# A change to a kernel

A Trainium2 kernel in raw Bass. Each change is traced through the code before it is run; then its result is given, and at the end why.

## The inputs

From the reference program:

~~~python
kernel_name = 'mk_gps_d1_gnn_r8_b9fd58'
~~~

The reference program's inputs, by name, type and shape:

~~~text
x: float32 [1250, 512]
src: int32 [20000]
dst: int32 [20000]
edge_attr_8: float32 [20000, 8]
L0_gnn_Wq: float32 [512, 512]
L0_gnn_bq: float32 [512]
L0_gnn_Wk: float32 [512, 512]
L0_gnn_bk: float32 [512]
L0_gnn_Wv: float32 [512, 512]
L0_gnn_bv: float32 [512]
L0_gnn_Wo: float32 [512, 512]
L0_gnn_bo: float32 [512]
L0_mix_w_qkv: float32 [1536, 512]
L0_mix_w_out: float32 [512, 512]
L0_mix_gamma: float32 [512]
L0_ffn_Wg: float32 [512, 8]
L0_ffn_W1: float32 [8, 512, 1024]
L0_ffn_b1: float32 [8, 1024]
L0_ffn_W2: float32 [8, 1024, 512]
L0_ffn_b2: float32 [8, 512]
~~~

## The kernel

This version passes the check below. Parts that the changes do not touch are left out, as marked.

~~~python
import numpy as np
import concourse.bass as bass
from concourse import mybir
from contextlib import ExitStack
F32, BF16, I32 = mybir.dt.float32, mybir.dt.bfloat16, mybir.dt.int32
F32R = mybir.dt.float32r
ALU, ACT, AX = mybir.AluOpType, mybir.ActivationFunctionType, mybir.AxisListType
P = 128
N, D = 1250, 512
HEADS, DK = 8, 64
E = 20000
NT = (N + P - 1) // P
NPAD = NT * P
LAST = N - (NT - 1) * P
KC = D // P
EPS = 1e-5
EP = 125
ET = E // EP
EG = 4
GROUPS = ET // EG
# ... lines 21 to 26 stand in the diff
ROWS = N + E // S
RT = (ROWS + P - 1) // P
MG = (RT + 3) // 4
REC = 2 + HEADS
BIG = 1e30
NOBODY = 1e6
NONODE = 4096.0
YW = DK + 1
NE, HID = 8, 1024
HC = HID // P
TOPK = 2
XT = (TOPK * N + NE * (P - 1) + NE) // P
# ... lines 39 to 41 left out
class Steps:
    def __init__(self, eng, sem):
        self.eng, self.sem, self.done, self.base, self.k = eng, sem, 0, None, 0
    def link(self, ins):
        ins.then_inc(self.sem, 1)
        self.k += 1
        self.eng.wait_ge(self.sem, self.k + (self.done if self.base is None else self.base))
# ... lines 49 to 56 left out
def gps_layer(nc, x, src, dst, edge_attr, Wq, bq, Wk, bk, Wv, bv, Wo, bo, w_qkv, w_out, gamma,
              Wg, W1, b1, W2, b2, out):
    ctx = ExitStack()
    with ctx:
        base = ((nc.sbuf_base + 63) // 64) * 64
        def at(name, kb, shape, dt=F32):
            return place(name, shape, dt, base + int(kb * KB))
# ... lines 64 to 67 left out
        def sem(name):
            return ctx.enter_context(nc.semaphore(name))
# ... lines 70 to 85 left out
        bias_q = at("bias_q", 6, [P, D])
        bias_k = at("bias_k", 8, [P, D])
        bias_v = at("bias_v", 10, [P, D])
# ... lines 89 to 94 left out
        before = at("before", 97, [P, 2, EG, P], BF16)
# ... lines 96 to 104 left out
        onehot_loT = at("onehot_loT", 128, [P, ET, P], BF16)
        onehot_hi = at("onehot_hi", 168, [P, ET, NT], BF16)
# ... lines 107 to 109 left out
        first_b = at("first_b", 191.5, [P, ET, 2, NT], BF16)
# ... lines 111 to 114 left out
        parts = at("parts", 174, [P, ET, 2])
# ... lines 116 to 128 left out
        XNT = at("XNT", 36, [P, KC, NPAD])
        Wqkv = at("Wqkv", 56, [P, 3, KC, D])
        send = [at(f"send{j}", 80 + 2 * j, [P, D]) for j in range(2)]
        xn = [at(f"xn{j}", 84 + 2 * j, [P, D]) for j in range(2)]
        XNs = at("XNs", 88, [P, KC, P])
        raw = at("raw", 56, [P, 12, D])
# ... lines 135 to 156 left out
        table = at("table", 6, [P, RT, S, REC])
        YR = at("YR", 44, [P, RT, HEADS, YW])
# ... lines 159 to 161 left out
        logit = at("logit", 145.125, [P, KVB, S, HEADS])
        prob = at("prob", 145.625, [P, KVB, S, HEADS])
        rowmax = at("rowmax", 143.5625, [P, RT, HEADS])
        rowfloor = at("rowfloor", 146.125, [P, HEADS])
# ... lines 166 to 173 stand in the diff
        Y = at("Y", 176, [P, NT + 1, HEADS, YW])
        yden = at("yden", 202, [P, NT, HEADS])
# ... lines 176 to 179 left out
        hn = at("hn", 72, [P, NT, D])
# ... lines 181 to 190 left out
        pos_i = at("pos_i", 193.75, [P, TOPK, NT], I32)
# ... lines 192 to 202 left out
        W1_s = at("W1_s", 124, [P, 2, 2, KC * HID], F32R)
        W2_s = at("W2_s", 60, [P, 2, 2, HC * D], F32R)
# ... lines 205 to 209 left out
        back = at("back", 36, [P, 4, D])
        psum = ctx.enter_context(nc.psum_tensor("psum", [P, 8, 512], F32))
        bank = [psum[:, i, :] for i in range(8)]
        def bf(b):
            return bank[b][:, 0:256].bitcast(BF16)
        sent_h = nc.dram_tensor("tokens_by_expert", [XT * P, D], F32, kind="Internal").ap()
        got_y = nc.dram_tensor("expert_rows", [XT * P, D], F32, kind="Internal").ap()
        q_dram = nc.dram_tensor("q_rows", [NPAD, D], F32, kind="Internal").ap()
        x_dram = nc.dram_tensor("residual", [NPAD, D], F32, kind="Internal").ap()
        kv_dram = nc.dram_tensor("kv_rows", [NPAD, 2 * D], F32, kind="Internal").ap()
        table_d = nc.dram_tensor("sorted_edges", [RT * P * S, REC], F32, kind="Internal").ap()
        names = """consts edges_in pad_ready x_in empty_ready empty_out onehot_lo_ready loT_psum loT_ready
            same_psum before_ready counts_psum counts_ready first_ready rowcount_ready prefix_psum
            found_psum places_ready staged dve gp xn_ready tr_psum tr_done unit_psum send_ready
# ... lines 224 to 234 stand in the diff
        gath = [sem(f"gathered{j}") for j in range(KVB)]
        sent = [sem(f"sent{j}") for j in range(2)]
        hrow_in = [sem(f"hrow_in{j}") for j in range(2)]
        y_out = [sem(f"y_out{j}") for j in range(2)]
# ... lines 239 to 245 stand in the diff
            assert GROUPS == TURN * NT
            for g in range(TURN):
                step(g, 0, g, max(0, 2 - g), 0)
            with eng.Fori(1, NT - 1) as n:
# ... lines 250 to 256 left out
        def _(sp):
# ... lines 258 to 261 left out
            sp.dma_start(src_i[0:EP, :], src.rearrange("(p t) -> p t", t=ET)).then_inc(q.edges_in, 16)
            sp.dma_start(dst_i[0:EP, :], dst.rearrange("(p t) -> p t", t=ET)).then_inc(q.edges_in, 16)
            sp.dma_start(att[0:EP, :], edge_attr.rearrange("(p t) h -> p (t h)", t=ET)).then_inc(q.edges_in, 16)
            for i, w in enumerate((Wq, Wk, Wv)):
                sp.dma_start(Wqkv[:, i, :, :], w.rearrange("(k p) d -> p k d", p=P)).then_inc(wts["wqkv"], 16)
            def row(to, b, arrived):
                sp.dma_start(to[:, :], b.rearrange("(a d) -> a d", a=1).broadcast_to([P, D])).then_inc(arrived, 16)
            for t, b in ((bias_q, bq), (bias_k, bk), (bias_v, bv), (bias_o, bo)):
                row(t, b, wts["bias"])
            sp.wait_ge(q.empty_ready, 1)
            sp.dma_start(table_d.rearrange("(p r) c -> p (r c)", p=P), empty[:, :, :]).then_inc(q.empty_out, 16)
            sp.wait_ge(q.zero_ready, 1)
# ... lines 274 to 286 stand in the diff
                sp.wait_ge(scat[j], 16 * (ET // 2))
            sp.dma_start(table[:, :, :, :], table_d.rearrange("(t p s) c -> p t (s c)", p=P, s=S)
                         .rearrange("p t (s c) -> p t s c", s=S)).then_inc(wts["table"], 16)
            for i in range(NT):
                sp.wait_ge(q.x_done, i + 1)
# ... lines 292 to 295 left out
            sp.dma_start(Wo_s[:, :, :], Wo.rearrange("(k p) d -> p k d", p=P)).then_inc(wts["wo"], 16)
            def load_up(e):
                sp.dma_start(W1_s[:, (e + 1) % 2, 1, :].bitcast(F32).rearrange("p (k h) -> p k h", k=KC),
                             W1[e, :, :].rearrange("(k p) h -> p k h", p=P)).then_inc(w1_in[e % 2], 16)
            def load_down(e):
                sp.dma_start(W2_s[:, (e + 1) % 2, 1, :].bitcast(F32).rearrange("p (k d) -> p k d", k=HC),
                             W2[e, :, :].rearrange("(k p) d -> p k d", p=P)).then_inc(w2_in[e % 2], 16)
# ... lines 303 to 310 left out
            sp.dma_start(Wg_s[:, :, :], Wg.rearrange("(k p) e -> p k e", p=P)).then_inc(wts["wg"], 16)
            sp.wait_ge(q.owners_ready, 1)
            for e in range(2):
                load_bias(b2_s, b2, e, b2_in)
            sp.wait_ge(q.tokens_sent, 16 * NT * TOPK)
            load_down(1)
            for e in range(2, NE):
                last = sp.value_load(tile_end_i[0:1, e - 2:e - 1], min_val=1, max_val=XT)
                sp.wait_ge(q.hid_psum, last)
                load_up(e)
                sp.wait_ge(q.hid_biased, last)
                load_bias(b1_s, b1, e, b1_in)
                sp.wait_ge(q.ye_psum, last)
                load_down(e)
                sp.wait_ge(q.ye_ready, last + 2)
                load_bias(b2_s, b2, e, b2_in)
            for i in range(NT):
                sp.wait_ge(q.combined, TOPK * (i + 1))
# ... lines 329 to 331 left out
        def _(gp):
# ... lines 333 to 361 left out
            gp.memset(empty[:, :, 2:REC], -BIG).then_inc(q.empty_ready, 1)
            gp.wait_ge(q.places_ready, 1)
            gp.wait_ge(q.empty_out, 16)
            def scatter(n, b, left):
# ... lines 366 to 369 left out
                gp.tensor_copy(stage_r[b][:, :, :], records[:, bass.ds(n * SG, SG), :]).then_inc(q.staged, 1)
                gp.wait_ge(q.staged, n + 1)
                apart(gp)
                for j in range(SG):
                    gp.indirect_dma_start(table_d, bass.IndirectOffsetOnAxis(ap=stage_i[b][0:EP, j:j + 1], axis=0),
                                          stage_r[b][0:EP, j, :], None,
                                          bounds_check=RT * P * S - 1, oob_is_err=False).then_inc(scat[b], 16)
# ... lines 377 to 385 left out
                gp.wait_ge(q.kv_zero, b + 1)
# ... lines 387 to 394 stand in the diff
                gp.wait_ge(q.idx_ready, t + 1)
                apart(gp)
                gp.indirect_dma_start(QG[b][:, :], None, q_dram,
                                      bass.IndirectOffsetOnAxis(ap=idx[b][:, S:S + 1], axis=0),
                                      bounds_check=N - 1, oob_is_err=False).then_inc(gath[b], 16)
                for s in range(S):
                    gp.indirect_dma_start(KV[b][:, s, :], None, kv_dram,
                                          bass.IndirectOffsetOnAxis(ap=idx[b][:, s:s + 1], axis=0),
                                          bounds_check=N - 1, oob_is_err=False).then_inc(gath[b], 16)
# ... lines 404 to 408 left out
            with gp.Fori(0, (RT - KVB) // KVB) as n:
# ... lines 410 to 412 left out
                    gather(n * KVB + u + KVB, u)
# ... lines 414 to 450 stand in the diff
                    gp.wait_ge(q.combined, m - 3)
                gp.indirect_dma_start(back[:, m % 4, :], None, got_y, bass.IndirectOffsetOnAxis(ap=pos_i[:, k, i:i + 1], axis=0),
                                      bounds_check=XT * P - 1, oob_is_err=False).then_inc(back_in[m % 4], 16)
        @block.scalar
        def _(act):
            act.wait_ge(q.consts, 1)
            act.wait_ge(q.var_ready, 1)
            act.activation(rstd[:, :], mv[:, :, 1], ACT.Sqrt, bias=eps_c[:, :]).then_inc(q.std_ready, 1)
            def transposed(g, to):
                act.wait_ge(q.tr_psum, g + 1)
                act.copy(to, bank[g % 2][:, :].rearrange("p (a b) -> p a b", a=KC)).then_inc(q.tr_done, 1)
            for i in range(NT):
                transposed(i, XNT[:, :, i * P:(i + 1) * P])
            act.wait_ge(q.tr_done, NT)
            act.copy(XNs[:, :, :], XNT[:, :, 0:P]).then_inc(q.xs_ready, 1)
            def sort_act(g, n, u, first, last):
                if not last:
                    act.wait_ge(q.loT_psum, g + 1)
# ... lines 469 to 475 stand in the diff
                    act.wait_ge(q.counts_psum, g - 1)
                    apart(act)
                    bk = bank[4 + u % 2]
                    act.copy(count[:, bass.ds((g - 2) * EG, EG), :], bk[:, 0:EG * NT].rearrange("p (a b) -> p a b", a=EG))
                    act.copy(within[:, bass.ds((g - 2) * EG, EG), :],
# ... lines 481 to 488 stand in the diff
            for g in range(12):
                transposed(NT + 4 + g, mixT[:, :, g * P:(g + 1) * P])
            for i in range(NT):
                act.wait_ge(q.q_sub, i + 1)
                act.activation(qs[i % 2][:, :], qs[i % 2][:, :], ACT.Exp).then_inc(q.q_exp, 1)
                if i >= 1:
                    act.wait_ge(q.qt_psum, i)
                    act.copy(QT[:, :, (i - 1) * P:i * P], bank[(i - 1) % 2][:, :].rearrange("p (a b) -> p a b", a=KC)).then_inc(q.qt_done, 1)
            act.wait_ge(q.qt_psum, NT)
            act.copy(QT[:, :, (NT - 1) * P:NPAD], bank[(NT - 1) % 2][:, :].rearrange("p (a b) -> p a b", a=KC)).then_inc(q.qt_done, 1)
# ... lines 499 to 503 left out
            for i in range(NT):
                act.wait_ge(q.ke_psum, i + 1)
                act.copy(KE[0:rows_of(i), i, :], bank[i % 2][0:rows_of(i), :]).then_inc(q.ke_done, 1)
            for i in range(NT):
                act.wait_ge(q.mixvar_ready, i + 1)
                act.activation(rstd[:, i:i + 1], mv[:, i, 1:2], ACT.Sqrt, bias=eps_c[:, :]).then_inc(q.mixstd_ready, 1)
            act.wait_ge(q.x_done, NT)
# ... lines 511 to 520 left out
            def copy_rows(t, b):
                act.wait_ge(q.y_psum, t + 1)
                apart(act)
                act.copy(YR[:, bass.ds(t, 1), :, 0:DK],
                         bank[b][:, :].rearrange("p (a h d) -> p a h d", a=1, h=HEADS)).then_inc(q.y_copied, 1)
            exp_rows(0, 0)
            with act.Fori(0, RT // KVB) as n:
# ... lines 528 to 530 left out
            copy_rows(RT - 1, (RT - 1) % KVB)
            for g in range(MG):
# ... lines 533 to 538 stand in the diff
                act.wait_ge(q.yt_psum, i + 1)
                act.copy(YT[:, :, i * P:(i + 1) * P], bank[i % 2][:, :].rearrange("p (a b) -> p a b", a=KC)).then_inc(q.yt_done, 1)
            act.wait_ge(q.var_ready, 2)
            act.activation(rstd[:, :], mv[:, :, 1], ACT.Sqrt, bias=eps_c[:, :]).then_inc(q.std_ready, 1)
            for i in range(NT):
                act.wait_ge(q.ht_psum, i + 1)
                act.copy(HT[:, :, i * P:(i + 1) * P], bank[i % 2][:, :].rearrange("p (a b) -> p a b", a=KC)).then_inc(q.ht_done, 1)
# ... lines 546 to 555 left out
            def tokens_high(i, b, more=True):
# ... lines 557 to 560 left out
                act.copy(hTt[:, b, 0, :, :], bank[0][:, :].rearrange("p (a b) -> p a b", a=KC)).then_inc(q.th_high, 1)
            def hidden(i, b):
# ... lines 563 to 565 left out
                act.copy(hidT[:, 0, :, :], psum[:, 3:5, :].rearrange("p a (c n) -> p (a c) n", c=4)).then_inc(q.hidT_high, 1)
            act.wait_ge(q.tokens_sent, 16 * NT * TOPK)
# ... lines 568 to 584 left out
        def _(pe):
# ... lines 586 to 596 left out
            pe.wait_ge(wts["wqkv"], 48)
            def sort_pe(g, n, u, first, last):
                if not last:
                    pe.wait_ge(q.onehot_lo_ready, g + 1)
                    for c in range(EG):
                        mm = nc.tensor.transpose(bf(u % 2)[:, c * P:(c + 1) * P], onehot_lo[:, u, c, :], identb[:, :])
                    mm.then_inc(q.loT_psum, 1)
# ... lines 604 to 612 stand in the diff
                    if not isinstance(g, int) or g >= 4:
                        pe.wait_ge(q.counts_ready, g - 3)
# ... lines 615 to 655 stand in the diff
                if u >= 2:
                    pe.wait_ge(q.lin_done, u - 1)
                for c in range(KC):
                    mm = nc.tensor.matmul(bank[2 + u % 2][:, :], XNT[:, c, i * P:(i + 1) * P], w_of(c), start=c == 0, stop=c == KC - 1)
# ... lines 660 to 709 left out
            pe.wait_ge(q.x_done, NT)
# ... lines 711 to 723 left out
            pe.wait_ge(q.nodes_ready, 1)
            pe.wait_ge(q.y_copied, RT + KVB)
# ... lines 726 to 732 stand in the diff
                for t in ts:
                    mm = nc.tensor.transpose(bank[2 + g % 2][0:HEADS, (t % 4) * P:(t % 4 + 1) * P], nodes8[:, t, :], ident[:, :])
                mm.then_inc(q.lt_psum, 1)
            pe.wait_ge(q.m_scan, 1)
# ... lines 737 to 755 stand in the diff
                if i >= 2:
                    pe.wait_ge(q.yt_done, i - 1)
# ... lines 758 to 760 left out
            pe.wait_ge(wts["wo"], 16)
# ... lines 762 to 768 left out
            for i in range(NT):
                pe.wait_ge(q.h_ready, i + 1)
                if i >= 2:
                    pe.wait_ge(q.ht_done, i - 1)
                for c in range(KC):
                    mm = nc.tensor.transpose(bank[i % 2][:, c * P:(c + 1) * P], hn[:, i, c * P:(c + 1) * P], ident[:, :])
                mm.then_inc(q.ht_psum, 1)
            pe.wait_ge(wts["wg"], 16)
            pe.wait_ge(q.wo_done, NT)
            pe.wait_ge(q.ht_done, NT)
# ... lines 779 to 782 left out
            pe.wait_ge(q.both_ready, 1)
            nc.tensor.matmul(bank[3][:, 0:NT * NE], low_f[:, :], both[:, :, :].rearrange("p t e -> p (t e)"), start=True, stop=True)
            nc.tensor.matmul(bank[4][:, 0:NT * NE], ones_f[:, :], both[:, :, :].rearrange("p t e -> p (t e)"), start=True, stop=True).then_inc(q.ranks_psum, 1)
            pe.wait_ge(q.owners_ready, 1)
# ... lines 787 to 842 left out
        def _(dve):
# ... lines 844 to 854 left out
            for i in range(NT):
                if i >= 2:
                    dve.wait_ge(q.tr_psum, i - 1)
                V_.tensor_scalar(xn[i % 2][:, :], X[:, i, :], mv[:, i, 0:1], rstd[:, i:i + 1], ALU.subtract, ALU.mult).then_inc(q.xn_ready, 1)
# ... lines 859 to 864 left out
            v.link(V_.tensor_tensor(onehot_hi[:, :, :], iota10[:, :].unsqueeze(1).broadcast_to([P, ET, NT]),
                                    hi_b[:, :].unsqueeze(2).broadcast_to([P, ET, NT]), ALU.is_equal))
            V_.tensor_copy(records[:, :, 0], dst_i[:, :])
# ... lines 868 to 877 stand in the diff
                        dve.wait_ge(q.counts_psum, g - 3)
                    V_.tensor_tensor(onehot_lo[:, u, :, :], iotab[:, :].unsqueeze(1).broadcast_to([P, EG, P]),
                                     lo_b[:, bass.ds(g * EG, EG)].unsqueeze(2).broadcast_to([P, EG, P]), ALU.is_equal).then_inc(q.onehot_lo_ready, 1)
                if not first:
                    dve.wait_ge(q.same_psum, g - 1)
                    if not isinstance(g, int) or g >= 4:
# ... lines 884 to 890 stand in the diff
            dve.wait_ge(q.counts_ready, ET // EG)
# ... lines 892 to 895 left out
            v.link(V_.tensor_scalar(deg[:, :], upto[:, ET - 1, :], float(S - 1), None, ALU.add))
            v.link(V_.tensor_copy(deg_i[:, :], deg[:, :]))
# ... lines 898 to 903 stand in the diff
            v.link(V_.tensor_copy(tot[:, :], bank[3][:, NT:2 * NT]))
            v.link(V_.tensor_tensor_scan(blk0[:, :], tot[:, :], zeros_r[:, 0:NT], 0.0, ALU.add, ALU.add))
            v.link(V_.tensor_tensor(blk0[:, :], blk0[:, :], tot[:, :], ALU.subtract))
            v.link(V_.tensor_tensor(start4[:, :], rows_in[:, :], blk0[:, :], ALU.add))
# ... lines 908 to 918 stand in the diff
                v.enter(n, 4)
                for b in range(2):
                    g = n * 2 + b
                    dve.wait_ge(q.found_psum, g + 1)
                    v.link(V_.tensor_tensor(found[:, :, :, :], bank[6 + b][:, 0:LG * 2 * NT].rearrange("p (a b c) -> p a b c", a=LG, b=2),
                                            onehot_hi[:, bass.ds(g * LG, LG), :].unsqueeze(2).broadcast_to([P, LG, 2, NT]), ALU.mult))
                    v.link(V_.tensor_reduce(parts[:, bass.ds(g * LG, LG), :], found[:, :, :, :], AX.X, ALU.add))
                    dve.nop().then_inc(q.parts_ready, 1)
            v.leave(ET // LG // 2)
            dve.wait_ge(q.parts_ready, ET // LG)
            v.link(V_.scalar_tensor_tensor(place_f[:, :], parts[:, :, 0], 256.0, parts[:, :, 1], ALU.mult, ALU.add))
            v.link(V_.tensor_tensor(place_f[:, :], place_f[:, :], ranks[:, :], ALU.add))
# ... lines 931 to 936 stand in the diff
            v.link(V_.tensor_scalar(block_f[:, :], block_f[:, :], -1.0, None, ALU.add))
            v.link(V_.tensor_scalar(nodebase[:, :], block_f[:, :], float(P), None, ALU.mult))
            v.link(V_.tensor_copy(block_i[:, :], block_f[:, :]))
            def q_finish(i):
                dve.wait_ge(q.q_exp, i + 1)
                t = qs[i % 2][:, :].rearrange("p (h d) -> p h d", h=HEADS)
# ... lines 943 to 945 left out
                V_.tensor_tensor(t, t, qrec[:, :].unsqueeze(2).broadcast_to([P, HEADS, DK]), ALU.mult).then_inc(q.q_ready, 1)
# ... lines 947 to 977 left out
            for c in range(KC):
                dve.wait_ge(q.m_psum, c + 1)
                V_.tensor_scalar(Mx[:, c, :], bank[4 + c % 2][:, :], krec[:, c:c + 1], None, ALU.mult).then_inc(q.m_ready, 1)
            dve.wait_ge(wts["gamma"], 16)
            def mix_finish(i):
# ... lines 983 to 985 left out
                V_.tensor_scalar(m, bank[2 + i % 3][:, :], mv[:, i, 0:1], rstd[:, i:i + 1], ALU.subtract, ALU.mult).then_inc(q.mix_copied, 1)
                dve.wait_ge(q.mix_copied, i + 1)
                v.link(V_.tensor_tensor(m, m, gamma_b[:, :], ALU.mult))
                V_.tensor_tensor(X[:, i, :], X[:, i, :], m, ALU.add).then_inc(q.x_done, 1)
                dve.wait_ge(q.x_done, i + 1)
# ... lines 991 to 998 left out
            dve.wait_ge(wts["table"], 16)
# ... lines 1000 to 1003 left out
            def logits(t, b):
# ... lines 1005 to 1011 left out
                V_.tensor_tensor(lg, lg, rowfloor[:, :].unsqueeze(1).broadcast_to([P, S, HEADS]), ALU.subtract).then_inc(q.logit_ready, 1)
            def weigh(t, b):
                dve.wait_ge(q.prob_ready, t + 1)
                p, val = prob[:, b, :, :], KV[b][:, :, D:2 * D].rearrange("p s (h d) -> p s h d", h=HEADS)
                V_.tensor_tensor(val[:, 0:SD], val[:, 0:SD], p[:, 0:SD].unsqueeze(3).broadcast_to([P, SD, HEADS, DK]), ALU.mult).then_inc(q.pv_ready, 1)
# ... lines 1017 to 1029 left out
            dve.wait_ge(q.den_ready, RT)
            v.link(V_.tensor_copy(nodes8[:, :, :], table[:, :, 0, 1:2].broadcast_to([P, RT, HEADS])))
# ... lines 1032 to 1047 stand in the diff
            dve.wait_ge(q.m_back, 1)
            v.link(V_.tensor_scalar(Mrow[:, :, :], bank[4][:, 0:RT * HEADS].rearrange("p (t h) -> p t h", h=HEADS), -BIG / 10, None, ALU.max))
            V_.tensor_tensor(rowmax[:, :, :], rowmax[:, :, :], Mrow[:, :, :], ALU.subtract).then_inc(q.w_ready, 1)
            v.link(V_.memset(Y[:, :, :, :], 0.0))
            dve.wait_ge(q.w_exp, 1)
            dve.nop().then_inc(q.merged, 2)
            def node_onehot(t, j):
                V_.tensor_scalar(onehot_n[:, j, :], iota256[:, :], node_off[:, bass.ds(t, 1)], None, ALU.is_equal).then_inc(q.onehot_n_ready, 1)
# ... lines 1056 to 1077 left out
            for i in range(NT):
                V_.tensor_tensor(YN[:, i, :].rearrange("p (h d) -> p h d", h=HEADS), Y[:, i, :, 0:DK],
                                 yden[:, i, :].unsqueeze(2).broadcast_to([P, HEADS, DK]), ALU.mult).then_inc(q.yn_ready, 1)
# ... lines 1081 to 1091 left out
            for i in range(NT):
                V_.tensor_scalar(hn[:, i, :], X[:, i, :], mv[:, i, 0:1], rstd[:, i:i + 1], ALU.subtract, ALU.mult).then_inc(q.h_ready, 1)
# ... lines 1094 to 1116 left out
            V_.tensor_tensor(both[:, :, :], both[:, :, :], over(valid), ALU.mult).then_inc(q.both_ready, 1)
            v.link(V_.tensor_tensor(picked[:, :, :, :], pick[:, :, :, :], rp[:, :, :].unsqueeze(1).broadcast_to([P, TOPK, NT, NE]), ALU.mult))
            v.link(V_.tensor_reduce(gate[:, :, :], picked[:, :, :, :], AX.X, ALU.add))
            dve.wait_ge(q.ranks_psum, 1)
# ... lines 1121 to 1144 left out
            v.link(V_.tensor_scalar(owner_f[:, :], owner_f[:, :], NE - 1.0, None, ALU.min))
            v.link(V_.tensor_copy(owner_i[:, :], owner_f[:, :]))
            v.link(V_.tensor_scalar(owner_slot[:, :], owner_i[:, :], 1, None, ALU.bitwise_and))
            v.link(V_.tensor_scalar(owner_slot[:, :], owner_slot[:, :], 0, None, ALU.is_equal))
# ... lines 1149 to 1154 stand in the diff
                V_.tensor_tensor(hTt[:, b, 1, :, :], bank[0][:, :].rearrange("p (a b) -> p a b", a=KC), hTt[:, b, 0, :, :].bitcast(F32),
                                 ALU.subtract).then_inc(q.th_ready, 1)
            def hidden_bias(i, b):
                slot = dve.value_load(owner_slot[0:1, bass.ds(i, 1)], min_val=0, max_val=1)
                dve.wait_ge(q.hid_psum, i + 1)
                V_.tensor_tensor(hid[:, b, :], psum[:, 1:3, :].rearrange("p a n -> p (a n)"),
                                 b1_s[:, bass.ds(slot, 1), :].rearrange("p a n -> p (a n)"), ALU.add).then_inc(q.hid_biased, 1)
# ... lines 1162 to 1194 left out
            for m in range(NT * TOPK):
# ... lines 1196 to 1198 left out
                if k:
                    dve.wait_ge(q.combined, m)
                V_.scalar_tensor_tensor(X[0:r, i, :], back[0:r, m % 4, :], gate[0:r, k, i:i + 1], X[0:r, i, :],
                                        ALU.mult, ALU.add).then_inc(q.combined, 1)
# ... lines 1203 to 1220 left out
~~~

## The check

Each version is built for the chip and then run in the instruction-level simulator with its race detector on. The run must end, and the outputs must be finite and agree with the reference within bounds. A version can fail by a data race, a semaphore race, a deadlock, NaN or inf, wrong values, a read of memory that it has not written, or a refusal by the build. The simulator fills memory that was never written with NaN and refuses most reads of bytes that still belong to an earlier tile.

## Change 1, to the kernel above

~~~diff
--- before.py
+++ after.py
@@ -21,6 +21,7 @@
 TURN = 4
 KVB = 4
 SD = 2
+VA = 5
 SG = 10
 LG = 16
 S = 4
@@ -166,8 +167,8 @@
         idx = [at(f"idx{b}", 13.6875 + 0.03125 * b, [P, S + 1], I32) for b in range(KVB)]
         nodes8 = at("nodes8", 202, [P, RT, HEADS])
         LT = at("LT", 148, [HEADS, RT * P])
-        seg = at("seg", 173.25, [HEADS, RT * P + 1])
-        nodes_c = at("nodes_c", 198.4375, [HEADS, 4 * P + 1])
+        seg = at("seg", 172.75, [HEADS, RT * P + 1])
+        nodes_c = [at(f"nodes_c{j}", 197.375 + 2.125 * j, [HEADS, 4 * P + 1]) for j in range(2)]
         node_off = at("node_off", 205.5, [P, RT])
         Mrow = at("Mrow", 202, [P, RT, HEADS])
         onehot_n = at("onehot_n", 148, [P, 4, 2 * P])
@@ -224,11 +225,11 @@
             kt_psum kmax_ready kt_exp ke_psum ke_done q_sub q_exp q_ready qt_psum qt_done ctx_psum
             ctx_ready m_psum m_ready mix_psum mix_copied mixvar_ready mixstd_ready var_ready
             std_ready kv_zero idx_ready pv_act logit_ready prob_ready pv_ready y_psum y_copied lt_psum
-            lt_done nodes_ready seg_chunk m_back m_scan w_ready w_exp onehot_n_ready yr_scaled
+            lt_done nodes_ready seg_chunk seg_scaled nodes_in m_back m_scan w_ready w_exp onehot_n_ready yr_scaled
             merge_psum merged yn_ready yt_psum yt_done wo_psum wo_done x_away x_back xs_ready
             lin_psum lin_done zero_ready zero_out den_ready parts_ready weights_split th_high hidT_high tokens_sent
             th_psum th_ready hid_psum hid_biased hid_ready hidT_psum hidT_ready ye_psum ye_ready
-            owners_ready both_ready ranks_psum combined back_zero x_done h_ready ht_psum ht_done
+            owners_ready both_ready ranks_psum combined  x_done h_ready ht_psum ht_done
             r_psum r_ready r_exp out_done records_ready act_passed pool_passed""".split()
         q = {n: sem(n) for n in names}
         scat = [sem(f"scattered{j}") for j in range(2)]
@@ -239,7 +240,7 @@
         w1_in, w2_in, b1_in, b2_in, cast = (
             [sem(f"{n}{j}") for j in range(2)] for n in ("w1_in", "w2_in", "b1_in", "b2_in", "high_parts"))
         back_in = [sem(f"back_in{j}") for j in range(4)]
-        wts = {n: sem("in_" + n) for n in ("wqkv", "raw", "rawo", "bias", "gamma", "table", "wo", "wg")}
+        wts = {n: sem("in_" + n) for n in ("wqkv", "raw", "raw2", "rawo", "bias", "gamma", "table", "wo", "wg")}
         q = type("Semaphores", (), q)
         block = ctx.enter_context(nc.Block())
         def in_turns(eng, step):
@@ -274,13 +275,16 @@
             sp.dma_start(sent_h.rearrange("(t p) d -> p t d", p=P), zero_rows[:, :].unsqueeze(1).broadcast_to([P, XT, D])).then_inc(q.zero_out, 16)
             sp.wait_ge(q.empty_out, 16)
             sp.dma_start(raw_o[:, :, :], w_out.rearrange("(g p) d -> p g d", p=P)).then_inc(wts["rawo"], 16)
+            q_rows, kv_rows = (d.rearrange("(t p) d -> p t d", p=P) for d in (q_dram, kv_dram))
             with sp.Fori(0, NT) as n:
-                for u in range(3):
-                    rows = (q_dram if u == 0 else kv_dram).rearrange("(t p) d -> p t d", p=P)[:, bass.ds(n, 1), :] \
-                        .rearrange("p a d -> p (a d)")
-                    sp.wait_ge(q.send_ready, n * 3 + u + 1)
-                    sp.dma_start(rows if u == 0 else rows[:, (u - 1) * D:u * D], send[u % 2][:, :]).then_inc(sent[u % 2], 16)
-            sp.dma_start(raw[:, :, :], w_qkv.rearrange("(g p) d -> p g d", p=P)).then_inc(wts["raw"], 16)
+                for u, rows in enumerate((q_rows, kv_rows[:, :, 0:D])):
+                    sp.wait_ge(q.send_ready, n * 2 + u + 1)
+                    sp.dma_start(rows[:, bass.ds(n, 1), :].rearrange("p a d -> p (a d)"), send[u][:, :]).then_inc(sent[u], 16)
+            sp.dma_start(raw[:, 0:8, :], w_qkv[0:8 * P, :].rearrange("(g p) d -> p g d", p=P)).then_inc(wts["raw"], 16)
+            for i in range(NT):
+                sp.wait_ge(q.send_ready, 2 * NT + i + 1)
+                sp.dma_start(kv_rows[:, i, D:2 * D], send[i % 2][:, :]).then_inc(sent[i % 2], 16)
+            sp.dma_start(raw[:, 8:12, :], w_qkv[8 * P:12 * P, :].rearrange("(g p) d -> p g d", p=P)).then_inc(wts["raw2"], 16)
             sp.wait_ge(q.places_ready, 1)
             row(gamma_b, gamma, wts["gamma"])
             for j in range(2):
@@ -387,8 +391,8 @@
             for b in range(KVB - 1):
                 clear(b)
             gp.wait_ge(wts["table"], 16)
-            gp.wait_ge(sent[0], 16 * 2 * NT)
-            gp.wait_ge(sent[1], 16 * NT)
+            for j in range(2):
+                gp.wait_ge(sent[j], 16 * 3 * NT // 2)
             def gather(t, b):
                 gp.tensor_copy(idx[b][:, 0:S], table[:, bass.ds(t, 1), :, 0].rearrange("p a s -> p (a s)"))
                 gp.tensor_copy(idx[b][:, S:S + 1], table[:, bass.ds(t, 1), 0, 1]).then_inc(q.idx_ready, 1)
@@ -414,37 +418,41 @@
             for t in range(RT // KVB * KVB, RT):
                 gp.wait_ge(q.y_psum, t - KVB + 1)
                 gather(t, t % KVB)
+            for g in range(MG):
+                gp.wait_ge(q.seg_chunk, g + 1)
+                a = seg[:, 4 * P * g:min(4 * P * g + 4 * P, RT * P)]
+                gp.tensor_scalar(a, a, -BIG, None, ALU.mult).then_inc(q.seg_scaled, 1)
             gp.wait_ge(q.w_exp, 1)
             with gp.Fori(0, RT) as t:
                 y = YR[:, bass.ds(t, 1), :, :].rearrange("p a h d -> p (a h) d")
                 gp.tensor_tensor(y, y, rowmax[:, bass.ds(t, 1), :].rearrange("p a h -> p (a h)").unsqueeze(2)
                                  .broadcast_to([P, HEADS, YW]), ALU.mult).then_inc(q.yr_scaled, 1)
-            gp.wait_ge(q.owners_ready, 1)
-            for i in range(NT):
-                for k in range(TOPK):
-                    gp.indirect_dma_start(sent_h, bass.IndirectOffsetOnAxis(ap=pos_i[:, k, i:i + 1], axis=0), hn[:, i, :], None,
-                                          bounds_check=XT * P - 1, oob_is_err=False).then_inc(q.tokens_sent, 16)
-            def split(e, n, parts, width):
-                b, half = (e + 1) % 2, width // 2
+            def split_weights(e, n):
+                b, parts, half = (e + 1) % 2, (W1_s, W2_s)[n], KC * HID // 2
+                if e >= 2 or n == 0:
+                    gp.wait_ge((b1_in, b2_in)[n][e % 2], 16 * (e // 2 + 1))
+                gp.wait_ge((w1_in, w2_in)[n][e % 2], 16 * (e // 2 + 1))
                 for j in range(2):
                     o = slice(j * half, (j + 1) * half)
                     gp.dma_start(parts[:, b, 0, o], parts[:, b, 1, o].bitcast(F32)).then_inc(cast[j], 16)
                 for j in range(2):
                     o = slice(j * half, (j + 1) * half)
-                    gp.wait_ge(cast[j], 16 * (n + 1))
+                    gp.wait_ge(cast[j], 16 * (2 * e + n + 1))
                     i = gp.tensor_tensor(parts[:, b, 1, o], parts[:, b, 1, o].bitcast(F32), parts[:, b, 0, o].bitcast(F32), ALU.subtract)
                 i.then_inc(q.weights_split, 1)
-            for e in range(NE):
-                gp.wait_ge(b1_in[e % 2], 16 * (e // 2 + 1))
-                gp.wait_ge(w1_in[e % 2], 16 * (e // 2 + 1))
-                split(e, 2 * e, W1_s, KC * HID)
-                gp.wait_ge(b2_in[e % 2], 16 * (e // 2 + 1))
-                gp.wait_ge(w2_in[e % 2], 16 * (e // 2 + 1))
-                split(e, 2 * e + 1, W2_s, HC * D)
+            for e, n in ((0, 0), (0, 1), (1, 0)):
+                split_weights(e, n)
+            gp.wait_ge(q.owners_ready, 1)
+            for i in range(NT):
+                for k in range(TOPK):
+                    gp.indirect_dma_start(sent_h, bass.IndirectOffsetOnAxis(ap=pos_i[:, k, i:i + 1], axis=0), hn[:, i, :], None,
+                                          bounds_check=XT * P - 1, oob_is_err=False).then_inc(q.tokens_sent, 16)
+            split_weights(1, 1)
+            for e in range(2, NE):
+                for n in range(2):
+                    split_weights(e, n)
             gp.wait_ge(y_out[0], 16 * ((XT + 1) // 2))
             gp.wait_ge(y_out[1], 16 * (XT // 2))
-            gp.memset(back[:, :, :], 0.0).then_inc(q.back_zero, 1)
-            gp.wait_ge(q.back_zero, 1)
             for m in range(NT * TOPK):
                 i, k = divmod(m, TOPK)
                 if m >= 4:
@@ -469,7 +477,7 @@
                     apart(act)
                     act.copy(onehot_loT[:, bass.ds(g * EG, EG), :], bf(u % 2).rearrange("p (a b) -> p a b", a=EG)).then_inc(q.loT_ready, 1)
                 if not last and u == 3 and not (isinstance(n, int) and n == NT - 1):
-                    act.wait_ge(q.unit_psum, n * 3 + 3)
+                    act.wait_ge(q.unit_psum, n * 2 + 2)
                     apart(act)
                     act.copy(XNs[:, :, :], XNT[:, :, bass.ds(n * P + P, P)]).then_inc(q.xs_ready, 1)
                 if not first:
@@ -481,8 +489,8 @@
                              bk[:, EG * NT:2 * EG * NT].rearrange("p (a b) -> p a b", a=EG)).then_inc(q.counts_ready, 1)
             in_turns(act, sort_act)
             act.wait_ge(q.rowcount_ready, 1)
-            act.wait_ge(sent[0], 16 * 2 * NT)
-            act.wait_ge(sent[1], 16 * NT)
+            for j in range(2):
+                act.wait_ge(sent[j], 16 * 3 * NT // 2)
             act.wait_ge(q.zero_out, 16)
             for g in range(4):
                 transposed(NT + g, WoT[:, :, g * P:(g + 1) * P])
@@ -533,6 +541,9 @@
                 w = min(4 * P, RT * P - 4 * P * g)
                 act.wait_ge(q.lt_psum, g + 1)
                 act.copy(LT[:, 4 * P * g:4 * P * g + w], bank[g % 2][0:HEADS, 0:w]).then_inc(q.lt_done, 1)
+                if g >= 2:
+                    act.wait_ge(q.seg_chunk, g - 1)
+                act.copy(nodes_c[g % 2][:, 1:w + 1], bank[2 + g % 2][0:HEADS, 0:w]).then_inc(q.nodes_in, 1)
             act.wait_ge(q.w_ready, 1)
             act.activation(rowmax[:, :, :], rowmax[:, :, :], ACT.Exp).then_inc(q.w_exp, 1)
             for i in range(NT):
@@ -604,9 +615,8 @@
                 if first != 2 and last != 2:
                     pe.wait_ge(q.loT_ready, g)
                     for c in range(EG):
-                        t = bass.ds((g - 1) * EG + c, 1)
-                        mm = nc.tensor.matmul(bank[2 + (u - 1) % 2][:, c * P:(c + 1) * P], onehot_loT[:, t, :].rearrange("p a b -> p (a b)"),
-                                              onehot_loT[:, t, :].rearrange("p a b -> p (a b)"), start=True, stop=True)
+                        low = onehot_loT.rearrange("p (g c) b -> p g c b", c=EG)[:, bass.ds(g - 1, 1), c, :].rearrange("p a b -> p (a b)")
+                        mm = nc.tensor.matmul(bank[2 + (u - 1) % 2][:, c * P:(c + 1) * P], low, low, start=True, stop=True)
                     mm.then_inc(q.same_psum, 1)
                 if not first:
                     pe.wait_ge(q.before_ready, g - 1)
@@ -615,41 +625,55 @@
                     for lhs, off in ((onehot_lo[:, (u - 2) % TURN, :, :], 0), (before[:, u % 2, :, :], EG)):
                         for c in range(EG):
                             mm = nc.tensor.matmul(bank[4 + u % 2][:, (off + c) * NT:(off + c + 1) * NT], lhs[:, c, :],
-                                                  onehot_hi[:, bass.ds((g - 2) * EG + c, 1), :].rearrange("p a b -> p (a b)"),
+                                                  onehot_hi.rearrange("p (g c) b -> p g c b", c=EG)[:, bass.ds(g - 2, 1), c, :]
+                                                  .rearrange("p a b -> p (a b)"),
                                                   start=True, stop=True)
                     mm.then_inc(q.counts_psum, 1)
-                if u < 3 and not last:
+                if u < 2 and not last:
                     if u == 0:
                         pe.wait_ge(q.xs_ready, n + 1)
-                    if u == 0 and not (isinstance(n, int) and n == 0):
-                        pe.wait_ge(q.send_ready, n * 3)
-                    if u == 2:
-                        pe.wait_ge(q.send_ready, n * 3 + 1)
+                        if not isinstance(n, int) or n > 0:
+                            pe.wait_ge(q.send_ready, n * 2)
                     for c in range(KC):
-                        mm = nc.tensor.matmul(bank[6 + u % 2][:, :], XNs[:, c, :], Wqkv[:, u, c, :], start=c == 0, stop=c == KC - 1)
+                        mm = nc.tensor.matmul(bank[6 + u][:, :], XNs[:, c, :], Wqkv[:, u, c, :], start=c == 0, stop=c == KC - 1)
                     mm.then_inc(q.unit_psum, 1)
             in_turns(pe, sort_pe)
+            pe.wait_ge(q.counts_ready, GROUPS)
+            def values(i):
+                if i >= 2:
+                    pe.wait_ge(q.send_ready, 2 * NT + i - 1)
+                for c in range(KC):
+                    mm = nc.tensor.matmul(bank[4 + i % 2][:, :], XNT[:, c, i * P:(i + 1) * P], Wqkv[:, 2, c, :], start=c == 0, stop=c == KC - 1)
+                mm.then_inc(q.unit_psum, 1)
+            values(0)
             pe.wait_ge(q.rowcount_ready, 1)
             nc.tensor.matmul(bank[3][:, 0:NT], low_f[:, :], rows_f[:, :], start=True, stop=True)
             nc.tensor.matmul(bank[3][:, NT:2 * NT], ones_f[:, :], rows_f[:, :], start=True, stop=True).then_inc(q.prefix_psum, 1)
+            for i in range(1, VA):
+                values(i)
+            pe.wait_ge(q.first_ready, 1)
+            pe.wait_ge(q.send_ready, 2 * NT)
+            def look_up(g, b):
+                for c in range(LG):
+                    mm = nc.tensor.matmul(bank[6 + b][:, c * 2 * NT:(c + 1) * 2 * NT],
+                                          onehot_loT[:, g * LG + c, :],
+                                          first_b[:, g * LG + c, :, :].rearrange("p a b -> p (a b)"),
+                                          start=True, stop=True)
+                mm.then_inc(q.found_psum, 1)
+            look_up(0, 0)
+            look_up(1, 1)
+            for g in range(2, ET // LG):
+                pe.wait_ge(q.parts_ready, g - 1)
+                look_up(g, g % 2)
+            for i in range(VA, NT):
+                values(i)
             pe.wait_ge(wts["rawo"], 16)
             for g in range(4):
                 transpose_tile(NT + g, raw_o[:, g, :])
-            pe.wait_ge(q.first_ready, 1)
-            def look_up(g, b):
-                for c in range(LG):
-                    mm = nc.tensor.matmul(bank[6 + b][:, c * 2 * NT:(c + 1) * 2 * NT],
-                                          onehot_loT[:, bass.ds(g * LG + c, 1), :].rearrange("p a b -> p (a b)"),
-                                          first_b[:, bass.ds(g * LG + c, 1), :, :].rearrange("p a b c -> p (a b c)"), start=True, stop=True)
-                mm.then_inc(q.found_psum, 1)
-            look_up(0, 0)
-            look_up(1, 1)
-            with pe.Fori(0, ET // LG // 2 - 1) as n:
-                for b in range(2):
-                    pe.wait_ge(q.parts_ready, n * 2 + b + 1)
-                    look_up(n * 2 + b + 2, b)
             pe.wait_ge(wts["raw"], 16)
             for g in range(12):
+                if g == 8:
+                    pe.wait_ge(wts["raw2"], 16)
                 transpose_tile(NT + 4 + g, raw[:, g, :])
             pe.wait_ge(q.tr_done, NT + 16)
             def project(u, i, w_of):
@@ -726,7 +750,7 @@
             for g in range(MG):
                 if g >= 2:
                     pe.wait_ge(q.lt_done, g - 1)
-                    pe.wait_ge(q.seg_chunk, g - 1)
+                    pe.wait_ge(q.nodes_in, g - 1)
                 ts = range(4 * g, min(RT, 4 * g + 4))
                 for t in ts:
                     nc.tensor.transpose(bank[g % 2][0:HEADS, (t % 4) * P:(t % 4 + 1) * P], rowmax[:, t, :], ident[:, :])
@@ -737,19 +761,20 @@
             for t in range(RT):
                 mm = nc.tensor.transpose(bank[4][:, t * HEADS:(t + 1) * HEADS], LT[:, t * P:(t + 1) * P], ident[0:HEADS, 0:HEADS])
             mm.then_inc(q.m_back, 1)
-            def merge(t, j):
+            def merge(t, j, n=None):
+                rows = YR[:, t:t + 1] if n is None else YR[:, 0:RT // 4 * 4].rearrange("p (n j) h d -> p n j h d", j=4)[:, bass.ds(n, 1), j]
                 pe.wait_ge(q.onehot_n_ready, t + 1)
                 pe.wait_ge(q.yr_scaled, t + 1)
                 pe.wait_ge(q.merged, t + 1)
                 for b in range(2):
                     for h in range(2):
                         mm = nc.tensor.matmul(bank[4 * (j % 2) + 2 * b + h][:, 0:4 * YW], onehot_n[:, j, b * P:(b + 1) * P],
-                                              YR[:, bass.ds(t, 1), 4 * h:4 * h + 4, :].rearrange("p a h d -> p (a h d)"),
+                                              rows[:, :, 4 * h:4 * h + 4, :].rearrange("p a h d -> p (a h d)"),
                                               start=True, stop=True)
                 mm.then_inc(q.merge_psum, 1)
             with pe.Fori(0, RT // 4) as n:
                 for j in range(4):
-                    merge(n * 4 + j, j)
+                    merge(n * 4 + j, j, n)
             merge(RT - 1, 0)
             for i in range(NT):
                 pe.wait_ge(q.yn_ready, i + 1)
@@ -868,10 +893,14 @@
             V_.tensor_copy(records[:, :, 1], src_i[:, :])
             V_.tensor_copy(records[:, :, 2:REC], att[:, :].rearrange("p (t h) -> p t h", h=HEADS)).then_inc(q.records_ready, 1)
             def send_rows(n, u):
-                dve.wait_ge(q.unit_psum, n * 3 + u + 1)
-                if not (isinstance(n, int) and n == 0 and u < 2):
-                    dve.wait_ge(sent[u % 2], (n * 32, n * 16, n * 32 + 16)[u])
-                V_.tensor_tensor(send[u % 2][:, :], bank[6 + u % 2][:, :], (bias_q, bias_k, bias_v)[u][:, :], ALU.add).then_inc(q.send_ready, 1)
+                dve.wait_ge(q.unit_psum, n * 2 + u + 1)
+                if not isinstance(n, int) or n > 0:
+                    dve.wait_ge(sent[u], n * 16)
+                V_.tensor_tensor(send[u][:, :], bank[6 + u][:, :], (bias_q, bias_k)[u][:, :], ALU.add).then_inc(q.send_ready, 1)
+            def send_values(i):
+                dve.wait_ge(q.unit_psum, 2 * NT + i + 1)
+                dve.wait_ge(sent[i % 2], 16 * (NT + i // 2))
+                V_.tensor_tensor(send[i % 2][:, :], bank[4 + i % 2][:, :], bias_v[:, :], ALU.add).then_inc(q.send_ready, 1)
             def sort_dve(g, n, u, first, last):
                 if not last:
                     if not isinstance(g, int) or g >= TURN:
@@ -884,7 +913,7 @@
                         dve.wait_ge(q.counts_psum, g - 3)
                     V_.tensor_tensor(before[:, u % 2, :, :], bank[2 + u % 2].rearrange("p (a b) -> p a b", a=EG),
                                      lowb[:, :].unsqueeze(1).broadcast_to([P, EG, P]), ALU.mult).then_inc(q.before_ready, 1)
-                if u > 0 and not last:
+                if u in (1, 2) and not last:
                     send_rows(n, u - 1)
             dve.wait_ge(wts["bias"], 64)
             in_turns(dve, sort_dve)
@@ -898,6 +927,7 @@
             v.link(V_.tensor_scalar(deg_i[:, :], deg_i[:, :], S.bit_length() - 1, None, ALU.logical_shift_right))
             v.link(V_.tensor_copy(deg[:, :], deg_i[:, :]))
             V_.tensor_scalar(rows_f[:, :], deg[:, :], 1.0, None, ALU.max).then_inc(q.rowcount_ready, 1)
+            send_values(0)
             v.link(V_.tensor_tensor(first_f[:, :, :], upto[:, :, :], count[:, :, :], ALU.subtract))
             dve.wait_ge(q.prefix_psum, 1)
             v.link(V_.tensor_copy(rows_in[:, :], bank[3][:, 0:NT]))
@@ -908,11 +938,15 @@
             v.link(V_.tensor_scalar(start4[:, :], start4[:, :], float(S), None, ALU.mult))
             v.link(V_.tensor_tensor(first_f[:, :, :], first_f[:, :, :], start4[:, :].unsqueeze(1).broadcast_to([P, ET, NT]), ALU.add))
             v.link(V_.tensor_copy(first_i[:, :, :], first_f[:, :, :]))
+            send_values(1)
             v.link(V_.tensor_scalar(halves_i[:, :, :], first_i[:, :, :], 8, None, ALU.logical_shift_right))
             v.link(V_.tensor_copy(first_b[:, :, 0, :], halves_i[:, :, :]))
+            send_values(2)
             v.link(V_.tensor_scalar(halves_i[:, :, :], first_i[:, :, :], 255, None, ALU.bitwise_and))
             v.link(V_.tensor_copy(first_b[:, :, 1, :], halves_i[:, :, :]))
             dve.nop().then_inc(q.first_ready, 1)
+            for i in range(3, VA):
+                send_values(i)
             v.link(V_.tensor_tensor(within[:, :, :], within[:, :, :], onehot_hi[:, :, :], ALU.mult))
             v.link(V_.tensor_reduce(ranks[:, :], within[:, :, :], AX.X, ALU.add))
             with dve.Fori(0, ET // LG // 2) as n:
@@ -931,6 +965,8 @@
             dve.wait_ge(q.records_ready, 1)
             v.link(V_.tensor_copy(place_i[:, :], place_f[:, :]))
             dve.nop().then_inc(q.places_ready, 1)
+            for i in range(VA, NT):
+                send_values(i)
             v.link(V_.tensor_tensor(cmp_b[:, :, :], blk0[:, :].unsqueeze(1).broadcast_to([P, RT, NT]),
                                     tile0[:, :].unsqueeze(2).broadcast_to([P, RT, NT]), ALU.is_le))
             v.link(V_.tensor_reduce(block_f[:, :], cmp_b[:, :, :], AX.X, ALU.add))
@@ -1032,16 +1068,17 @@
             v.link(V_.tensor_tensor(node_off[:, :], table[:, :, 0, 1], nodebase[:, :], ALU.subtract))
             dve.nop().then_inc(q.nodes_ready, 1)
             dve.wait_ge(q.y_psum, RT)
-            V_.memset(seg[:, RT * P:RT * P + 1], -BIG)
-            v.link(V_.memset(nodes_c[:, 0:1], -1.0))
+            v.link(V_.memset(nodes_c[0][:, 0:1], -1.0))
             for g in range(MG):
                 w = min(4 * P, RT * P - 4 * P * g)
                 dve.wait_ge(q.lt_psum, g + 1)
-                V_.tensor_copy(nodes_c[:, 1:w + 1], bank[2 + g % 2][0:HEADS, 0:w]).then_inc(q.seg_chunk, 1)
+                here = nodes_c[g % 2]
+                dve.wait_ge(q.nodes_in, g + 1)
+                V_.tensor_tensor(seg[:, 4 * P * g:4 * P * g + w], here[:, 1:w + 1], here[:, 0:w], ALU.not_equal)
+                V_.tensor_copy(nodes_c[1 - g % 2][:, 0:1], here[:, w:w + 1]).then_inc(q.seg_chunk, 1)
                 dve.wait_ge(q.seg_chunk, g + 1)
-                v.link(V_.tensor_tensor(seg[:, 4 * P * g:4 * P * g + w], nodes_c[:, 1:w + 1], nodes_c[:, 0:w], ALU.not_equal))
-                v.link(V_.tensor_scalar(seg[:, 4 * P * g:4 * P * g + w], seg[:, 4 * P * g:4 * P * g + w], -BIG, None, ALU.mult))
-                v.link(V_.tensor_copy(nodes_c[:, 0:1], nodes_c[:, w:w + 1]))
+            dve.wait_ge(q.seg_scaled, MG)
+            v.link(V_.memset(seg[:, RT * P:RT * P + 1], -BIG))
             dve.wait_ge(q.lt_done, MG)
             v.link(V_.tensor_tensor_scan(LT[:, :], seg[:, 0:RT * P], LT[:, :], -BIG, ALU.add, ALU.max))
             V_.tensor_tensor_scan(LT[:, ::-1], seg[:, 1:RT * P + 1][:, ::-1], LT[:, ::-1], -BIG, ALU.add, ALU.max).then_inc(q.m_scan, 1)
@@ -1149,6 +1186,8 @@
             v.link(V_.tensor_scalar(owner_f[:, :], owner_f[:, :], 2.0, 1.0, ALU.mult, ALU.add))
             v.link(V_.tensor_copy(owner_need[:, :], owner_f[:, :]))
             dve.nop().then_inc(q.owners_ready, 1)
+            for j in range(2):
+                dve.wait_ge(b2_in[j], 16)
             dve.nop().then_inc(q.ye_ready, 2)
             def tokens_low(i, b):
                 dve.wait_ge(q.th_high, i + 1)
~~~

### Trace

1. Hunks in order.
 - VA=5.
 - seg moves to 172.75; nodes_c becomes two tiles at 197.375 and 199.5.
 - Semaphores: seg_scaled, nodes_in and raw2 are added, back_zero goes.
 - sp: q/k rows leave in the sort loop, v rows afterwards; raw is loaded in two parts.
 - gp: new sent totals, a seg scaling loop, weight splits partly ahead of the token scatter, memset of back removed.
 - act: unit_psum count, sent totals, copies into nodes_c.
 - PE: two products per turn, values(i) in banks 4/5, static look-up, re-cut views, merge view.
 - DVE: send_rows for two, send_values, chunk loop, b2_in waits.

2. Constants: NT=10, ET=160, GROUPS=40, ROWS=6250, RT=49, MG=13.

3. Sort loop, q and k. PE fills bank 6+u at u=0,1 and waits `send_ready, n * 2` at u=0. For n=1 that is 2, so both banks are drained. DVE sends at u=1,2 on unit_psum 2n+1 and 2n+2, waiting `sent[u], n * 16`. Trip 9 needs 144, which is nine DMAs on that buffer, with one in flight at a time. The act overwrite of XNs waits unit_psum 2n+2, which is both products of that turn. The counts agree.

4. Do values(i) collide in banks 4/5 with the count matrices? `pe.wait_ge(q.counts_ready, GROUPS)` requires 40, and act increments on its last copy out of bank 4+u%2. values(i) for i>=2 waits send_ready 20+i-1, which is send_values(i-2) done on that bank. Later users of banks 4/5 come after PE waits raw2, which sp issues only after send_ready 30. Closed.

5. Is there a cycle among PE, DVE and sp?
 - PE issues values(0), waits rowcount_ready (before DVE's send_values(0)), then issues the prefix products.
 - values(4) needs send_ready 23, meaning sends 0..2. DVE does those before first_ready, and send_values(2) needs only values(2).
 - PE then waits first_ready. Sends 3 and 4 need products already issued.
 - The look-up waits parts_ready g-1 (g=2 needs 1, g=9 needs 8), the old counts.
 - values(5) and (6) need sends 3 and 4; values(7) needs send 5, which DVE does after places_ready. What that needs from PE, the look-ups and values(5), is already issued.
 - send_values(i) waits 16*(10+i//2): 160 for i=0, 176 for i=2, 224 for i=9, which are the earlier DMAs of that buffer.
 - sp issues them in order and does not wait on places_ready until later.
 No cycle exists.

6. Look-up banks 6/7 after k and q: `pe.wait_ge(q.send_ready, 2 * NT)` stands before look_up. Bank 3 holds the prefix sums until DVE copies them before first_ready, and PE waits for that.

7. Raw over Wqkv. Both start at 56 KB. Wqkv is 3 x 8 KB; raw 0:8 covers 56..72, which is Wq and Wk, and 8:12 covers 72..80, which is Wv. The first load follows sp's wait for send_ready 20, hence unit_psum 20. The second follows send_ready 30. PE waits raw2 at g==8. No live weight is overwritten.

8. bias_v (10..12) is under table (6..13.66). sp loads table after its own wait for send_ready 30. gp and act both wait 16*3*10//2 = 240 on each sent: ten q or k rows plus five v rows, fifteen DMAs. The column halves are k at 0:D and v at D:2D, as before. YR spans 44..143.5 and is live beside KV, so the gather buffers should not lie on Wqkv or send. The address of KV is left out.

9. Space around seg. LT is 6272*4 = 25088 B from 148, ending at 172.5. seg is 25092 B from 172.75, ending at 197.254. nodes_c0 is 2052 B, ending at 199.379; nodes_c1 ends at 201.504; nodes8 starts at 202. These are disjoint. Y (176..198.3) overlaps seg and nodes_c0, but its memset follows m_back, which follows m_scan.

10. Chunk loop.
 - g=0: act copies ids, nodes_in 1. DVE compares and writes column 0 of nodes_c[1] with seg_chunk 1, then waits for it.
 - g=1: act fills columns 1.. of nodes_c[1], disjoint from column 0.
 - g=2: act waits seg_chunk 1 before reusing nodes_c[0]; PE waits nodes_in 1 and lt_done 1 before reusing banks 2 and 0.
 - g=12: w=128, and here[:,128] is written.
 Is the compare covered, since only the copy behind it increments? VectorE is a strict FIFO pipeline, and the records writes use the same form with their last instruction signalling. gp scales each chunk after seg_chunk g+1, and DVE waits `seg_scaled, MG` before the scans. The SBUF-only tensor_scalar is legal for gp. The linked memset of the last seg column is disjoint from gp's slices.

11. Merge view. YR[:,0:48] split as (n 4) gives row 4n+j, and 12 trips cover 0..47; merge(48,0) takes the plain slice. onehot_loT and onehot_hi split as (g c) select 4(g-1)+c and 4(g-2)+c, unchanged. Whether the placed tensor offers rearrange directly depends on place, which is left out.

12. Splits. cast counts are 2e+n+1: 1, 2, 3 for (0,0), (0,1), (1,0), then 4 for (1,1), in issue order. load_down(1) goes out only after tokens_sent, and (1,1) follows the scatter on gp, so no cycle forms. It targets 60..92, which holds hn (72..92), hence that place. The early ones write 92..124 and 124..188, clear of hn. Can they strike HT, YT or Wo_s? Those addresses and the sp waits before the first loads are left out. Each load does fill the half beside the split's half, and landing 172..188 over Y already demands the merge be over.

13. Without b2_in in the first two splits, who orders the first b2_s reads? DVE's `dve.wait_ge(b2_in[j], 16)` does. sp issues those loads after owners_ready, which DVE raised just before. For e>=2 the gp wait remains.

14. back without memset. Tiles 0..8 gather 128 valid rows. The last uses r=98 rows, and DVE reads `back[0:r, ...]`, so unfilled padding rows are never read. The removed wait guarded only that memset. Slot reuse still waits combined m-3.

15. Nothing printed fails. The riskiest access is the early split writing 92..108 and 124..140/156..172 before owners_ready, closed for hn by (1,1) standing after the scatter, but resting on unseen addresses for HT and YT. The forecast is a pass, with a data race there as the leading alternative.

Verdict before the run: it passes the check (chance of passing: 77 in 100).

### Result

The version passed the check.

## Why change 1 passed

A near version failed with a data race:

~~~text
RaceCondition: Single-core race (core 0)
READ(seg_161) without proper synchronization with prior op WRITE(seg_161) which is Pool instruction #577, but this READ is only synchronized with Pool instructions through #571.
Prior Instruction I-957 :  PL TensorScalarPtr wait:S[seg_chunk]>=1 out=[dt.float32@seg_161_set:[[6273, 8], [1, 512]]] in=[dt.float32@seg_161_set:[[6273, 8], [1, 512]], -1000000000000000000000000000000] op0=AluOpType.mult reverse0=False op1=AluOpType.bypass reverse1=False apply_transpose=False is_tensor_scalar_addr=False is_scalar_tensor_tensor=False is_tensor_tensor_scan=False negate_second_output=False  update:S[seg_scaled]++1
[cut]
~~~

From that version to this one:

~~~diff
--- before.py
+++ after.py
@@ -1078,4 +1078,6 @@
                 V_.tensor_copy(nodes_c[1 - g % 2][:, 0:1], here[:, w:w + 1]).then_inc(q.seg_chunk, 1)
                 dve.wait_ge(q.seg_chunk, g + 1)
+            dve.wait_ge(q.seg_scaled, MG)
+            v.link(V_.memset(seg[:, RT * P:RT * P + 1], -BIG))
             dve.wait_ge(q.lt_done, MG)
             v.link(V_.tensor_tensor_scan(LT[:, :], seg[:, 0:RT * P], LT[:, :], -BIG, ALU.add, ALU.max))
~~~

The change moves the scaling of `seg` by `-BIG` from VectorE to Pool, one chunk at a time, while the reader, the first `tensor_tensor_scan` over `seg[:, 0:RT * P]`, stays on VectorE. The easiest break is therefore that scan reading chunks which Pool is still multiplying. The line that keeps it right is `dve.wait_ge(q.seg_scaled, MG)`: Pool's thirteen multiplies each increment `seg_scaled` once, so 13 means every chunk is written.

The near version lacks that wait and the `memset` after it. Its message names a Pool multiply on `seg`, `out=[dt.float32@seg_161_set:[[6273, 8], [1, 512]]]`, with `update:S[seg_scaled]++1`, and a read synchronized with Pool only "through #571". The reading instruction is cut from the message; likely it is the first scan. The old kernel needed no such wait because VectorE did the multiply itself under `v.link`.

The other direction is ordered by `gp.wait_ge(q.seg_chunk, g + 1)`: Pool starts chunk g only after VectorE's increment that follows the compare. The rule, that a read of another engine's output needs a wait from which that engine's completion of the write follows, directly or through another engine's wait, is shown by the message and agrees with the Trainium skill's big-picture page, where engines synchronize only through semaphores.

The trace in hindsight. Step 10 decided it: it quotes `seg_scaled, MG` as standing before the scans, which is the line the near version lacks. Its chunk counts recount: MG is 13, and the last chunk has w=128.
Step 8 is right that sp loads table after its own wait for send_ready 30: sp passes that wait earlier in its queue, and the table load stands behind the `scat[j]` waits as well.
Step 10 leans on the compare being covered by the copy's later increment; the simulator accepted that, which settles nothing for the chip.
Steps 8, 11, 12 and 15 rested partly on left-out lines: the KV address, `place`, and the addresses of HT, YT and Wo_s. The pass settles these doubts for the checker only.

To carry over. When a change hands an in-place step on a buffer to another engine, check both directions: the new engine's wait before it writes, and, before the next read, the reader's wait from which the new engine's completion of every chunk it reads follows (here the full total, since the scan reads all thirteen).
